# A change to a kernel

A Trainium2 kernel in raw Bass. Each change is traced through the code before it is run; then its result is given, and at the end why.

## The inputs

The reference program's inputs, by name, type and shape:

~~~text
L0_attn_x: float32 [2, 2048, 256]
L0_attn_means: float32 [8, 256]
L0_attn_prompt_weight: float32 [16, 256]
L0_attn_x_proj_weight: float32 [64, 256]
L0_attn_dt_projs_weight: float32 [256, 32]
L0_attn_dt_projs_bias: float32 [256]
L0_attn_A_logs: float32 [256, 16]
L0_attn_Ds: float32 [256]
L0_ffn_w_gate: float32 [256, 8]
L0_ffn_w1: float32 [8, 256, 512]
L0_ffn_w3: float32 [8, 256, 512]
L0_ffn_w2: float32 [8, 512, 256]
~~~

## The kernel

This version passes the check below. Parts that the changes do not touch are left out, as marked.

~~~python
from contextlib import ExitStack
import concourse.bass as bass
from concourse import mybir
F32 = mybir.dt.float32
U32 = mybir.dt.uint32
I32 = mybir.dt.int32
ALU = mybir.AluOpType
ACT = mybir.ActivationFunctionType
AX = mybir.AxisListType.X
P = 128
BATCH, LEN, D = 2, 2048, 256
TOK = BATCH * LEN
NT = TOK // P
KC = D // P
NB = 8
NS, DTR = 16, 32
NX = DTR + 2 * NS
E, H = 8, 512
HC = H // P
ROWW = D + 2
FT = (2 * TOK) // P + E - 1
FTP = FT + 1
CH = 512
NCH = TOK // CH
CPB = LEN // CH
TPC = CH // P
DG = 32
# ... lines 28 to 38 stand in the diff
            return ctx.enter_context(nc.sbuf_tensor(name, shape, dt))
        def sem(name):
# ... lines 41 to 43 left out
        xs_d = dram("xs_d", [TOK, ROWW])
        xe_d = dram("xe_d", [FTP * P, ROWW])
        bc_d = dram("bc_d", [NCH, 2 * NS, CH])
        dd_d = dram("dd_d", [NCH * D, 2 * CH])
        acc_d = dram("acc_d", [TOK, D])
        y_d = dram("y_d", [2 * TOK + 2 * P, D])
        ring = sb("ring", [P, RING, NH, CH])
        bc = sb("bc", [P, 2, 2, NH, CH])
        late = sb("late", [P, 2 * 2 * CH + 2 * TPC * D])
        dd = late[:, 0:2048].rearrange("p (s r c) -> p s r c", s=2, r=2)
        w1 = sb("w1", [P, E * KC * H])
        w3 = sb("w3", [P, E * KC * H])
        w2x = sb("w2x", [P, NT * ROWW])
        w2 = w2x[:, 0:E * HC * D]
        row = w2x[:, :].rearrange("p (t c) -> p t c", c=ROWW)
        row_u = row.bitcast(U32)
        ya = late[:, 2048:3072].rearrange("p (t c) -> p t c", t=TPC)
        yb = late[:, 3072:4096].rearrange("p (t c) -> p t c", t=TPC)
        idb = sb("idb", [P, TPC], U32)
        ids = sb("ids", [P, NT], U32)
        state = sb("state", [P, G * NH])
        keep = sb("keep", [P, NCH])
        aneg = sb("aneg", [P, G * NH])
        ident = sb("ident", [P, P])
        fold = sb("fold", [P, DG])
        y1 = sb("y1", [P, P])
        meta = sb("meta", [P, SPI, 2])
        etab = sb("etab", [1, FTP], I32)
        pool = sb("pool", [P, 5128])
        xr = pool[:, 0:512].rearrange("p (s c) -> p s c", s=2)
        xt = pool[:, 512:1024].rearrange("p (s c) -> p s c", s=2)
# ... lines 75 to 87 stand in the diff
        dtb = sb("dtb", [1, D])
        one_row = sb("one_row", [1, CH])
        cpT = sb("cpT", [NB, NX])
        lo_c = sb("lo_c", [NB, NCH])
        hi_c = sb("hi_c", [NB, NCH])
        prob2 = sb("prob2", [P, NT])
# ... lines 94 to 154 left out
        pnat = cut(D, NS)
        xpnat = cut(D, NX)
# ... lines 157 to 175 stand in the diff
        out_ready out_put ye_put0 ye_put1 yb_put parts_in0 parts_in1 parts_in2 parts_in3 parts_in4 parts_in5 parts_in6
        parts_in7""".split()
        S = {n: sem(n) for n in names}
# ... lines 179 to 182 left out
        def apart(eng):
            eng.sem_inc(S["passed"], 1)
        def unit_index(chunk, g):
            return chunk * G + g
        @block.sync
        def _(sp):
# ... lines 189 to 191 left out
            with sp.Fori(1, NCH // 2) as i:
                for h in range(2):
                    sp.wait_ge(x_sem[h], 16 * i)
                    apart(sp)
                    sp.dma_start(xin[:, bass.ds(8 * i + 4 * h, TPC), :],
                                 x_v[bass.ds(2 * i + h, 1), :, :, :].rearrange("o p j d -> (o p) j d")).then_inc(x_sem[h], 16)
            sp.wait_ge(S["pad_ready"], 3)
            for s in range(2):
                sp.dma_start(xe_d.rearrange("(t s p) c -> s p t c", p=P, s=2)[s],
                             pad[:, s:s + 1, :].to_broadcast([P, FTP // 2, ROWW])).then_inc(S["pad_put"], 16)
            with sp.Fori(0, E) as e:
# ... lines 203 to 226 stand in the diff
                    apart(sp)
                    sp.wait_ge(S["dbu_done"], 2 * (unit_index(c, g) - 1))
                apart(sp)
                for q in range(P // DG):
                    sp.dma_start(dd[DG * q:DG * q + DG, g % 2, :, :].rearrange("p k c -> p (k c)"),
                                 dd_d[bass.ds(unit_index(c, g) * DG, DG), :]).then_inc(dd_in[g % 2], 16)
            def load_bc(c, parity):
                for q in range(P // DG):
                    for r in range(2):
                        n = r * NS + NH * q
                        src = bc_d[bass.ds(c, 1), n:n + NH, :].rearrange("o n c -> o (n c)").to_broadcast([DG, NH * CH])
                        sp.dma_start(bc[DG * q:DG * q + DG, parity, r, :, :] if isinstance(parity, int) else
                                     bc[DG * q:DG * q + DG, bass.ds(parity, 1), r, :, :], src).then_inc(S["bc_in"], 16)
            def load_w2():
                sp.wait_ge(S["xe_put1"], 16 * NT)
                sp.wait_ge(S["xe_put2"], 16 * NT)
# ... lines 243 to 273 stand in the diff
                sp.dma_start(xr[:, parity, :], v[:, 0:D]).then_inc(xr_in[parity], 16)
                sp.dma_start(meta[:, slot, :], v[:, D:ROWW]).then_inc(xr_in[parity], 16)
# ... lines 276 to 304 stand in the diff
                             w1[:, TPC * D * q:TPC * D * q + TPC * D]).then_inc(S["out_put"], 16)
            sp.wait_ge(S["bc_in"], 128 * (NCH + 1))
            sp.wait_ge(S["out_put"], 16 * NCH)
        @block.gpsimd
        def _(po):
# ... lines 310 to 351 left out
            def put_expert(j, slot, parity):
                po.wait_ge(S["ye_done"], j + 2)
                apart(po)
                po.indirect_dma_start(y_d[:, :], bass.IndirectOffsetOnAxis(ap=meta.bitcast(U32)[:, slot, 0:1], axis=0),
                                      ye[:, parity, :], None).then_inc(S[f"ye_put{parity}"], 16)
            def add_scan(c, n):
                po.wait_ge(S["yb_done"], c + 1)
                apart(po)
                po.indirect_dma_start(acc_d[:, :], bass.IndirectOffsetOnAxis(ap=idb[:, n:n + 1], axis=0), yb[:, n, :], None,
# ... lines 361 to 382 stand in the diff
        @block.scalar
        def _(ac):
            n_const = 0
            for dst, src in ((mnat, means_in), (pnat, prompt_in), (xpnat, xproj_in),
# ... lines 387 to 408 left out
            with ac.Fori(0, NCH // 2) as i:
                for h in range(2):
# ... lines 411 to 415 left out
                    for k, src in enumerate((fa[h], fb[h])):
                        ac.copy(xnT[:, h, k, :], src[:, :]).then_inc(S["ln_ev"], 1)
            ac.wait_ge(S["sqrt_v"], 1)
            ac.activation(rn, var, ACT.Sqrt, scale=float(D)).then_inc(S["sqrt_done"], 1)
            ac.wait_ge(S["gap_ready"], 1)
            ac.activation(pr, pr, ACT.Exp).then_inc(S["exp_gap"], 1)
# ... lines 422 to 451 stand in the diff
                if not (isinstance(c, int) and c == 0 and g < RING):
                    ac.wait_ge(S["sum_done"], u - RING + 1)
                for n in range(NH):
                    ins = ac.activation(ring[:, g % RING, n, :], dd[:, g % 2, 0, :], ACT.Exp,
                                        scale=aneg[:, NH * g + n:NH * g + n + 1])
                ins.then_inc(S["exp_done"], 1)
            def take_y(c, g, last=False):
                u = unit_index(c, g)
                ac.wait_ge(S["ytr_done"], u + 1)
                if not last:
# ... lines 462 to 472 stand in the diff
                u = unit_index(c, g)
# ... lines 474 to 494 stand in the diff
            def tanh(j, parity):
                ac.wait_ge(S["a_done"], j + 1)
                ac.activation(sg[:, parity, :], fa[parity][:, :], ACT.Tanh, scale=0.5).then_inc(S["tanh_done"], 1)
            def evac_ht(j):
                ac.wait_ge(S["htr_done"], j + 1)
                ac.copy(ht, pt[:, :]).then_inc(S["ht_done"], 1)
            def evac_y(j, parity, slot, before):
                ac.wait_ge(S["w2_done"], j + 1)
                ac.wait_ge(S[f"ye_put{parity}"], before)
                ac.activation(ye[:, parity, :], py[:, 0:D], ACT.Copy, scale=meta[:, slot, 1:2]).then_inc(S["ye_done"], 1)
            ac.sem_inc(S["ye_done"], 1)
# ... lines 506 to 543 stand in the diff
            def link(ins, base=0):
                chained[0] += 1
                ins.then_inc(S["chain"], 1)
                ve.wait_ge(S["chain"], base + chained[0])
            ve.memset(pad[:, :, 0:D], 0.0).then_inc(S["pad_ready"], 1)
            ve.sem_inc(S["acc_ready"], 1)
# ... lines 550 to 673 left out
            with ve.Fori(0, NCH) as q:
                x_q = xin[:, bass.ds(TPC * q, TPC), :]
                ve.wait_ge(S["acc_ready"], q + 1)
                link(ve.tensor_tensor(skip, row[:, bass.ds(TPC * q, TPC), 0:D],
                                      dsb.rearrange("p (o d) -> p o d", o=1).to_broadcast([P, TPC, D]), ALU.mult), q)
# ... lines 679 to 703 stand in the diff
                for half2 in range(2):
                    b_rows = bc[:, parity, 0, 2 * half2:2 * half2 + 2, :] if isinstance(parity, int) else \
                        bc[:, bass.ds(parity, 1), 0, 2 * half2:2 * half2 + 2, :].rearrange("p o n c -> p (o n) c")
                    if not (isinstance(c, int) and c == 0 and g == 0 and half2 == 0):
# ... lines 708 to 714 left out
                    for m in range(2):
                        n = 2 * half2 + m
                        r = ring[:, g % RING, n, :]
                        ve.tensor_tensor_scan(r, r, pb[:, CH * m:CH * m + CH], state[:, NH * g + n:NH * g + n + 1],
                                              ALU.mult, ALU.add).then_inc(S["scan_done"], 1)
# ... lines 720 to 758 stand in the diff
                ve.tensor_tensor(a, a, b2, ALU.add).then_inc(S["out_ready"], 1)
        @block.tensor
        def _(pe):
# ... lines 762 to 764 left out
            for k in range(KC):
# ... lines 766 to 770 left out
                ins = pe.transpose(pt[0:DTR, 192 + P * k:192 + P * k + P], dtnat[:, k, :], ident[:, :])
# ... lines 772 to 777 left out
            def turn_tokens(q):
# ... lines 779 to 781 left out
                for t in range(TPC):
                    pe.wait_ge(S["ln_rows"], TPC * q + t + 1)
                    for k, dst in enumerate((fa[h], fb[h])):
                        ins = pe.transpose(dst[:, P * t:P * t + P], row[:, TPC * q + t, P * k:P * k + P], ident[:, :])
                ins.then_inc(S["ln_tr"], 1)
            turn_tokens(0)
            for q in range(NCH):
# ... lines 789 to 791 left out
                for t in range(TPC):
                    col = 16 * (TPC * q + t)
                    for k in range(KC):
                        ins = pe.matmul(py[:, col:col + 16], xnT[:, q % 2, k, P * t:P * t + P], wg[:, k, :],
                                        start=(k == 0), stop=(k == KC - 1))
                ins.then_inc(S["ln_mm"], 1)
            pe.wait_ge(S["masks_ready"], 1)
            pe.wait_ge(S["pool_const"], 2)
            masks = mk.rearrange("p a t k -> p (a t k)")
# ... lines 801 to 826 stand in the diff
                pe.wait_ge(S["hc_done"], u + 1)
                if not (isinstance(c, int) and c == 0 and g == 0):
# ... lines 829 to 835 stand in the diff
                u = unit_index(c, g)
# ... lines 837 to 854 stand in the diff
                    ins = pe.transpose(pt[:, P * k:P * k + P], xr[:, parity, P * k:P * k + P], ident[:, :])
                ins.then_inc(S["xtr_done"], 1)
            def expert_of(j):
                apart(pe)
# ... lines 859 to 865 stand in the diff
                    ins.then_inc(done, 1)
            def turn_h(j, parity):
                pe.wait_ge(S["silu_done"], j + 1)
                for k in range(HC):
                    ins = pe.transpose(pt[:, P * k:P * k + P], sg[:, parity, P * k:P * k + P], ident[:, :])
                ins.then_inc(S["htr_done"], 1)
            def down(j, e):
                pe.wait_ge(S["ht_done"], j + 1)
                for k in range(HC):
                    ins = pe.matmul(py[:, 0:D], ht[:, P * k:P * k + P],
                                    w2[:, bass.ds(e * (HC * D) + D * k, D)], start=(k == 0), stop=(k == HC - 1))
                ins.then_inc(S["w2_done"], 1)
            pe.wait_ge(S["pr_de"], KC * NCH)
            pe.wait_ge(S["pr_xd"], NCH)
            pe.wait_ge(S["w13_in"], 16 * 2 * E)
            turn_x(0, 0, 32)
# ... lines 882 to 923 stand in the diff
def kernel(**inputs):
    import numpy as _np
# ... lines 926 to 941 left out
~~~

## The check

Each version is built for the chip and then run in the instruction-level simulator with its race detector on. The run must end, and the outputs must be finite and agree with the reference within bounds. A version can fail by a data race, a semaphore race, a deadlock, NaN or inf, wrong values, a read of memory that it has not written, or a refusal by the build. The simulator fills memory that was never written with NaN and refuses most reads of bytes that still belong to an earlier tile. The race detector takes semaphore waits and drains, with what follows from them, as order. Queue order serves between TensorE's matmuls and transposes, except in the row-tile case below; on another engine it does not order a compute instruction's write after an earlier compute instruction's read, whatever the distance. It also counts as data races, when nothing orders them, two engines on one PSUM bank and 32-partition quadrant, reads included; two matmuls from different row tiles of one tiling mode into one bank and quadrant; and two Pool instructions in which different Q7 cores both read or both write the same 16 partitions, the cores being counted from each operand's start partition. A wait on an engine's compute instruction covers its earlier compute instructions. Most reads of SBUF or PSUM bytes last written under another tensor's name are refused, padding included.

## Change 1, to the kernel above

~~~diff
--- before.py
+++ after.py
@@ -28,11 +28,10 @@
 G = D // DG
 NH = 4
 RING = 4
-SPI = 10
-TURNS = NCH - 1
+SPI = G
+REST = range(SPI * NCH + 1, FT)
 EPS_LN, EPS_NORM = 1e-5, 1e-12
 BIG = 3.0e38
-UNIT_OF_STEP = {0: 0, 1: 1, 2: 2, 3: 3, 5: 4, 6: 5, 7: 6, 8: 7}
 def program(nc, x_in, means_in, prompt_in, xproj_in, dtw_in, dtb_in, alog_in, ds_in, gate_in, w1_in, w3_in, w2_in, out):
     with ExitStack() as ctx:
         def sb(name, shape, dt=F32):
@@ -75,13 +74,16 @@
         sg = pool[:, 1024:2048].rearrange("p (s c) -> p s c", s=2)
         ht = pool[:, 2048:2560]
         ye = pool[:, 2560:3072].rearrange("p (s c) -> p s c", s=2)
-        xsr = pool[:, 0:TPC * ROWW].rearrange("p (t c) -> p t c", c=ROWW)
-        ut = pool[:, 1032:2056].rearrange("p (k c) -> p k c", k=KC)
-        xd = pool[:, 2056:2568]
-        el = [pool[:, 2568:3080], late[:, 3072:3584]]
-        ddst = [pool[:, 3080:4104].rearrange("p (k c) -> p k c", k=2), pool[:, 4104:5128].rearrange("p (k c) -> p k c", k=2)]
+        flat = ring[:, :, :, :].rearrange("p a b c -> p (a b c)")
+        def prep_buffers(v, el1, osort):
+            return dict(xsr=v[:, 0:TPC * ROWW].rearrange("p (t c) -> p t c", c=ROWW),
+                        ut=v[:, 1032:2056].rearrange("p (k c) -> p k c", k=KC), xd=v[:, 2056:2568], el=[v[:, 2568:3080], el1],
+                        dd=[v[:, 3080 + 1024 * h:4104 + 1024 * h].rearrange("p (k c) -> p k c", k=2) for h in range(KC)],
+                        osort=osort)
+        osort0 = sb("osort0", [NB, CH])
+        prep = [prep_buffers(pool, late[:, 3072:3584], osort0[:, :]),
+                prep_buffers(flat, flat[:, 5128:5640], flat[0:NB, 5640:6152])]
         over = late[0:NB, 3584:4096]
-        osort = sb("osort", [NB, CH])[:, :]
         iota512 = sb("iota512", [NB, CH])
         xprojT = sb("xprojT", [P, KC, NX])
         dtwT = sb("dtwT", [DTR, D])
@@ -157,19 +159,23 @@
         dtnat = cut(KC * DTR).rearrange("p (k r) -> p k r", k=KC)
         mT = cut(KC * NB).rearrange("p (k r) -> p k r", k=KC)
         pT = cut(KC * NS).rearrange("p (k r) -> p k r", k=KC)
-        skip = pool[:, 0:TPC * D].rearrange("p (t c) -> p t c", c=D)
+        skip = pool[:, 5128 - TPC * D:5128].rearrange("p (t c) -> p t c", c=D)
         def ps(name, cols):
             return ctx.enter_context(nc.psum_tensor(name, [P, cols], F32))
         pb = ps("pb", 1024)
         fa = [ps("fa0", 512), ps("fa1", 512)]
         fb = [ps("fb0", 512), ps("fb1", 512)]
+        pz = fb[1]
         pt = ps("pt", 512)
         py = ps("py", 512)
+        rows_ps = [(fa[0][:, :], fb[0][:, :]), (pb[:, 0:512], pb[:, 512:1024])]
+        x_ps = [fa[1], py]
+        delta_ps = [fb[1], pt]
         names = """passed x_in0 x_in1 const_in pad_ready pad_put w13_in w2_in ln_stats ln_sd ln_rows ln_tr ln_ev
         ln_mm acc_ready acc_put pool_const dve_const small_tr small_cp cp_ready norm_sq norm_sqrt
         norm_ready sqrt_v sqrt_done chain masks_ready ranks_ready gap_ready exp_gap probs_ready pos_ready
         ffn_pos_ready pool_step xs_put0 xs_put1 xe_put1 xe_put2 aneg_exp
-        xs_in pr_tr pr_ut pr_os pr_x pr_xd pr_dp pr_ab pr_ex pr_ln pr_de pr_du bc_put dd_put0 dd_put1 pr_ids
+        xs_in0 xs_in1 pr_tr pr_ut pr_os pr_x pr_xd pr_dp pr_ab pr_ex pr_ln pr_de pr_du bc_put0 bc_put1 dd_put00 dd_put01 dd_put10 dd_put11 pr_ids pr_re
         bc_in dd_in0 dd_in1 exp_done dbu_done scan_done keep_done h_ready hc_done sum_done y1_done ytr_done
         ya_done yb_done idb_done
         xr_in0 xr_in1 xtr_done xt_done a_done b_done tanh_done s1_done silu_done htr_done ht_done w2_done ye_done
@@ -203,24 +209,23 @@
                 for w, src in ((w1, w1_in), (w3, w3_in)):
                     sp.dma_start(w[:, bass.ds(e * (KC * H), KC * H)].rearrange("p (k h) -> p k h", k=KC),
                                  src[bass.ds(e, 1), :, :].rearrange("o (k p) h -> (o p) k h", p=P)).then_inc(S["w13_in"], 16)
+            xs_v = xs_d.rearrange("(q j p) c -> q p j c", p=P, j=TPC)
+            def load_sorted(c):
+                sp.wait_ge(S[f"xs_put{c // CPB}"], 16 * NT // BATCH)
+                if c >= 2:
+                    sp.wait_ge(S["pr_tr"], c - 1)
+                    sp.wait_ge(S["pr_ids"], c - 1)
+                sp.dma_start(prep[c % 2]["xsr"], xs_v[c]).then_inc(S[f"xs_in{c % 2}"], 16)
+            load_sorted(0)
             acc_v = acc_d.rearrange("(q j p) d -> q p j d", p=P, j=TPC)
             for q in range(NCH):
                 sp.wait_ge(S["acc_ready"], q + 2)
                 sp.dma_start(acc_v[q], xin[:, TPC * q:TPC * q + TPC, :]).then_inc(S["acc_put"], 16)
-            xs_v = xs_d.rearrange("(q j p) c -> q p j c", p=P, j=TPC)
-            def load_sorted(c):
-                sp.wait_ge(S[f"xs_put{c // CPB}"], 16 * NT // BATCH)
-                if c == 0:
-                    sp.wait_ge(S["acc_ready"], NCH + 1)
-                else:
-                    sp.wait_ge(S["pr_tr"], c)
-                    sp.wait_ge(S["pr_ids"], c)
-                sp.dma_start(xsr, xs_v[c]).then_inc(S["xs_in"], 16)
             def store_dd(c):
                 for h in range(KC):
                     sp.wait_ge(S["pr_du"], KC * c + h + 1)
                     sp.dma_start(dd_d[D * c + P * h:D * c + P * h + P, :],
-                                 ddst[h].rearrange("p k c -> p (k c)")).then_inc(S[f"dd_put{h}"], 16)
+                                 prep[c % 2]["dd"][h].rearrange("p k c -> p (k c)")).then_inc(S[f"dd_put{c % 2}{h}"], 16)
             def load_dd(c, g):
                 if not (isinstance(c, int) and c == 0 and g < 2):
                     sp.wait_ge(S["exp_done"], unit_index(c, g) - 1)
@@ -243,31 +248,25 @@
                 for e in range(E):
                     sp.dma_start(w2[:, e * HC * D:(e + 1) * HC * D].rearrange("p (k d) -> p k d", k=HC),
                                  w2_in[e].rearrange("(k p) d -> p k d", p=P)).then_inc(S["w2_in"], 16)
-            load_sorted(0)
-            store_dd(0)
-            sp.wait_ge(S["dd_put0"], 16)
-            sp.wait_ge(S["dd_put1"], 16)
-            load_dd(0, 0)
-            sp.wait_ge(S["bc_put"], 16)
-            load_bc(0, 0)
-            load_dd(0, 1)
+            sp.wait_ge(S["acc_put"], 16 * NCH)
             load_sorted(1)
-            for k in range(G):
-                if 0 < k < G - 1:
-                    load_dd(0, k + 1)
-                if k + 2 < NCH:
-                    load_sorted(k + 2)
-                if k + 1 < NCH:
-                    store_dd(k + 1)
-                if k == 3:
-                    load_w2()
-                if k == 2:
-                    sp.wait_ge(S["bc_put"], 32)
-                    sp.wait_ge(S["bc_in"], 128)
-                    load_bc(1, 1)
-            sp.wait_ge(S["dd_put0"], 16 * NCH)
-            sp.wait_ge(S["dd_put1"], 16 * NCH)
-            sp.wait_ge(S["bc_put"], 16 * NCH)
+            for c in range(NCH):
+                if c + 2 < NCH:
+                    load_sorted(c + 2)
+                store_dd(c)
+                if c == 0:
+                    sp.wait_ge(S["bc_put0"], 16)
+                    load_bc(0, 0)
+                if c == 1:
+                    sp.wait_ge(S["dd_put00"], 16)
+                    sp.wait_ge(S["dd_put01"], 16)
+                    load_dd(0, 0)
+                    load_dd(0, 1)
+            load_w2()
+            for n in range(KC * 2):
+                sp.wait_ge(S[f"dd_put{n // 2}{n % 2}"], 16 * NCH // 2)
+            for n in range(2):
+                sp.wait_ge(S[f"bc_put{n}"], 16 * NCH // 2)
             xe_v = xe_d.rearrange("(t p) c -> t p c", p=P)
             def load_tile(j, parity, slot):
                 v = xe_v[bass.ds(j, 1), :, :].rearrange("o p c -> (o p) c")
@@ -276,29 +275,44 @@
             sp.wait_ge(S["pr_du"], KC * NCH)
             load_tile(0, 0, 0)
             load_tile(1, 1, 1)
-            with sp.Fori(0, TURNS) as i:
+            def turn(c):
                 for s in range(SPI):
-                    j = SPI * i + 1 + s
-                    k = UNIT_OF_STEP.get(s)
-                    if k is not None:
-                        load_dd(i + 1, k)
-                        if k == 3:
-                            sp.wait_ge(S["hc_done"], G * (i + 1))
+                    if not (isinstance(c, int) and s < 2):
+                        load_dd(c, s)
+                    if s == 3:
+                        if not isinstance(c, int):
+                            sp.wait_ge(S["hc_done"], G * c)
                             apart(sp)
-                            sp.wait_ge(S["bc_in"], 128 * (i + 2))
+                        sp.wait_ge(S["bc_in"], 128 * (c + 1))
+                        if not isinstance(c, int):
                             apart(sp)
-                            load_bc((i + 2) % NCH, i % 2)
+                        load_bc((c + 1) % NCH, (c + 1) % 2)
+                    j = SPI * c + 1 + s
                     sp.wait_ge(S["xtr_done"], j)
-                    apart(sp)
+                    if not isinstance(c, int):
+                        apart(sp)
                     load_tile(j + 1, s % 2, (s + 2) % SPI)
-            sp.wait_ge(S["w2_done"], FT)
+            turn(0)
+            with sp.Fori(1, NCH) as c:
+                turn(c)
+            for j in REST:
+                if j + 1 < FT:
+                    sp.wait_ge(S["xtr_done"], j)
+                    load_tile(j + 1, (j + 1) % 2, (j + 1) % SPI)
+            def load_part(dst, src):
+                for q in range(NCH):
+                    part = slice(TPC * D * q, TPC * D * q + TPC * D)
+                    sp.dma_start(dst[:, part], src.rearrange("(p r) d -> p (r d)", p=P)[:, part]).then_inc(S[f"parts_in{q}"], 16)
+            sp.wait_ge(S["sum_done"], G * NCH)
             sp.wait_ge(S["yb_put"], 16 * (TPC * NCH + 1))
+            load_part(flat, acc_d)
+            sp.wait_ge(S["b_done"], FT)
             sp.wait_ge(S["ye_put0"], 16 * ((FT + 1) // 2 + 1))
             sp.wait_ge(S["ye_put1"], 16 * (FT // 2 + 1))
             for q in range(NCH):
-                for dst, src in ((w1, acc_d), (w3, y_d[0:TOK, :]), (w2, y_d[TOK:2 * TOK, :])):
-                    sp.dma_start(dst[:, TPC * D * q:TPC * D * q + TPC * D],
-                                 src.rearrange("(p r) d -> p (r d)", p=P)[:, TPC * D * q:TPC * D * q + TPC * D]).then_inc(S[f"parts_in{q}"], 16)
+                part = slice(TPC * D * q, TPC * D * q + TPC * D)
+                for dst, src in ((w1, y_d[0:TOK, :]), (w3, y_d[TOK:2 * TOK, :])):
+                    sp.dma_start(dst[:, part], src.rearrange("(p r) d -> p (r d)", p=P)[:, part]).then_inc(S[f"parts_in{q}"], 16)
             for q in range(NCH):
                 sp.wait_ge(S["out_ready"], 2 * q + 2)
                 sp.dma_start(out.rearrange("b (p r) d -> (b p) (r d)", p=P // BATCH)[:, TPC * D * q:TPC * D * q + TPC * D],
@@ -361,22 +375,29 @@
                                       compute_op=ALU.add).then_inc(S["yb_put"], 16)
             po.wait_ge(S["acc_put"], 16 * NCH)
             po.wait_ge(S["yb_put"], 16)
-            with po.Fori(0, TURNS) as i:
+            def turn(c):
                 for s in range(SPI):
-                    k = UNIT_OF_STEP.get(s)
-                    if k is not None:
-                        u = unit_index(i + 1, k)
-                        po.wait_ge(S["h_ready"], u + 1)
+                    po.wait_ge(S["h_ready"], unit_index(c, s) + 1)
+                    if isinstance(c, int):
+                        c_rows = bc[:, 0, 1, :, :].rearrange("p n c -> p (n c)")
+                    else:
                         apart(po)
-                        c_rows = bc[:, bass.ds((i + 1) % 2, 1), 1, :, :].rearrange("p o n c -> p (o n c)")
-                        r = ring[:, k % RING, :, :].rearrange("p n c -> p (n c)")
-                        po.tensor_tensor(r, r, c_rows, ALU.mult).then_inc(S["hc_done"], 1)
-                        if k in (3, 4, 5, 6):
-                            add_scan(i, k - 3)
-                    put_expert(SPI * i + s, s, s % 2)
+                        c_rows = bc[:, bass.ds(c % 2, 1), 1, :, :].rearrange("p o n c -> p (o n c)")
+                    r = ring[:, s % RING, :, :].rearrange("p n c -> p (n c)")
+                    po.tensor_tensor(r, r, c_rows, ALU.mult).then_inc(S["hc_done"], 1)
+                    if s in (3, 4, 5, 6) and not isinstance(c, int):
+                        add_scan(c - 1, s - 3)
+                    put_expert(SPI * c + s, s, s % 2)
+            turn(0)
+            with po.Fori(1, NCH) as c:
+                turn(c)
+            for j in REST:
+                put_expert(j - 1, (j - 1) % SPI, (j - 1) % 2)
+                if 3 <= j - REST[0]:
+                    add_scan(NCH - 1, j - REST[0] - 3)
+            for n in range(len(REST) - 3, TPC):
+                add_scan(NCH - 1, n)
             put_expert(FT - 1, (FT - 1) % SPI, (FT - 1) % 2)
-            for n in range(TPC):
-                add_scan(NCH - 1, n)
             po.wait_ge(S["yb_put"], 16 * (TPC * NCH + 1))
             po.wait_ge(S["ye_put0"], 16 * ((FT + 1) // 2 + 1))
             po.wait_ge(S["ye_put1"], 16 * (FT // 2 + 1))
@@ -422,30 +443,35 @@
             ac.activation(aneg[:, :], aneg[:, :], ACT.Exp).then_inc(S["aneg_exp"], 1)
             def take_u(c):
                 ac.wait_ge(S["pr_tr"], c + 1)
-                if c:
-                    ac.wait_ge(S["pr_x"], c)
-                    ac.wait_ge(S["pr_du"], KC * c)
+                if c >= 2:
+                    ac.wait_ge(S["pr_x"], c - 1)
+                    ac.wait_ge(S["pr_du"], KC * (c - 1))
                 for k in range(KC):
-                    ac.copy(ut[:, k, :], (fa[0], fb[0])[k][:, :]).then_inc(S["pr_ut"], 1)
-            def prepare(c):
+                    ac.copy(prep[c % 2]["ut"][:, k, :], rows_ps[c % 2][k]).then_inc(S["pr_ut"], 1)
+            def take_x(c):
+                xd = prep[c % 2]["xd"]
                 ac.wait_ge(S["pr_x"], c + 1)
-                if c:
-                    ac.wait_ge(S["bc_put"], 16 * c)
-                    ac.wait_ge(S["pr_dp"], KC * c)
-                ac.copy(xd[0:NX, :], fa[1][0:NX, :]).then_inc(S["pr_xd"], 1)
+                if c >= 2:
+                    ac.wait_ge(S[f"bc_put{c % 2}"], 16 * (c // 2))
+                    ac.wait_ge(S["pr_dp"], KC * (c - 1))
+                ac.copy(xd[0:NX, :], x_ps[c % 2][0:NX, :]).then_inc(S["pr_xd"], 1)
                 ac.wait_ge(S["pr_xd"], c + 1)
-                ac.dma_start(bc_d[c], xd[DTR:NX, :]).then_inc(S["bc_put"], 16)
+                ac.dma_start(bc_d[c], xd[DTR:NX, :]).then_inc(S[f"bc_put{c % 2}"], 16)
+            def softplus_abs(c):
                 for h in range(KC):
                     ac.wait_ge(S["pr_dp"], KC * c + h + 1)
-                    if c:
-                        ac.wait_ge(S["pr_de"], KC * (c - 1) + h + 1)
-                    ac.activation(el[h], (fb[1], pt)[h][:, :], ACT.Abs).then_inc(S["pr_ab"], 1)
+                    if c >= 2:
+                        ac.wait_ge(S["pr_de"], KC * (c - 2) + h + 1)
+                    ac.activation(prep[c % 2]["el"][h], delta_ps[h][:, :], ACT.Abs).then_inc(S["pr_ab"], 1)
+            def softplus_ln(c):
                 for h in range(KC):
+                    e = prep[c % 2]["el"][h]
                     ac.wait_ge(S["pr_ab"], KC * c + h + 1)
-                    ac.activation(el[h], el[h], ACT.Exp, scale=-1.0).then_inc(S["pr_ex"], 1)
+                    ac.activation(e, e, ACT.Exp, scale=-1.0).then_inc(S["pr_ex"], 1)
                 for h in range(KC):
+                    e = prep[c % 2]["el"][h]
                     ac.wait_ge(S["pr_ex"], KC * c + h + 1)
-                    ac.activation(el[h], el[h], ACT.Ln, bias=1.0).then_inc(S["pr_ln"], 1)
+                    ac.activation(e, e, ACT.Ln, bias=1.0).then_inc(S["pr_ln"], 1)
             def exps(c, g):
                 u = unit_index(c, g)
                 ac.wait_ge(dd_in[g % 2], 64 * (c * (G // 2) + g // 2 + 1))
@@ -462,11 +488,11 @@
                     ac.wait_ge(S["sum_done"], u + 2)
                 if g == 0 and not (isinstance(c, int) and c == 0):
                     ac.wait_ge(S["yb_done"], c)
-                ac.copy(ya[:, :, DG * g:DG * g + DG], py[:, 384:512].rearrange("p (j d) -> p j d", j=TPC)).then_inc(S["ya_done"], 1)
+                ac.copy(ya[:, :, DG * g:DG * g + DG], pz[:, 384:512].rearrange("p (j d) -> p j d", j=TPC)).then_inc(S["ya_done"], 1)
             def hand_over(c):
                 ac.wait_ge(S["ya_done"], G * (c + 1))
                 ac.wait_ge(S["yb_put"], 64 * c + 16)
-                ac.copy(idb[:, :], ids[:, bass.ds(c * TPC, TPC)]).then_inc(S["idb_done"], 1)
+                ac.copy(idb[:, :], ids[:, c * TPC:c * TPC + TPC] if isinstance(c, int) else ids[:, bass.ds(c * TPC, TPC)]).then_inc(S["idb_done"], 1)
                 ac.wait_ge(S["idb_done"], c + 1)
                 ac.copy(yb[:, :, :].rearrange("p t c -> p (t c)"), ya[:, :, :].rearrange("p t c -> p (t c)")).then_inc(S["yb_done"], 1)
             def take_sum(c, g):
@@ -474,21 +500,17 @@
                 ac.wait_ge(S["sum_done"], u + 1)
                 if not (isinstance(c, int) and c == 0 and g == 0):
                     ac.wait_ge(S["ytr_done"], u)
-                ac.copy(y1[:, :], py[:, 256:384]).then_inc(S["y1_done"], 1)
+                ac.copy(y1[:, :], pz[:, 256:384]).then_inc(S["y1_done"], 1)
             take_u(0)
-            prepare(0)
+            take_x(0)
+            for c in range(NCH):
+                if c + 1 < NCH:
+                    take_u(c + 1)
+                softplus_abs(c)
+                if c + 1 < NCH:
+                    take_x(c + 1)
+                softplus_ln(c)
             ac.wait_ge(S["aneg_exp"], 2)
-            ac.wait_ge(S["acc_put"], 16 * NCH)
-            for k in range(G):
-                if k + 1 < NCH:
-                    take_u(k + 1)
-                exps(0, k)
-                if k >= 3:
-                    take_y(0, k - 3)
-                if k >= 2:
-                    take_sum(0, k - 2)
-                if k + 1 < NCH:
-                    prepare(k + 1)
             def evac_xt(j, parity):
                 ac.wait_ge(S["xtr_done"], j + 1)
                 ac.copy(xt[:, parity, :], pt[:, 0:D]).then_inc(S["xt_done"], 1)
@@ -506,38 +528,46 @@
             evac_xt(0, 0)
             tanh(0, 0)
             evac_xt(1, 1)
-            with ac.Fori(0, TURNS) as i:
-                c = i + 1
+            for h in range(KC):
+                ac.wait_ge(S[f"dd_put1{h}"], 16 * NCH // 2)
+            def take_units(c, k):
+                if k >= 3:
+                    take_y(c, k - 3)
+                elif not (isinstance(c, int) and c == 0):
+                    take_y(c - 1, k + G - 3, last=(isinstance(c, int) and k == 2))
+                if k >= 2:
+                    if not (isinstance(c, int) and c == NCH):
+                        take_sum(c, k - 2)
+                elif not (isinstance(c, int) and c == 0):
+                    take_sum(c - 1, k + G - 2)
+            def turn(c):
                 for s in range(SPI):
-                    j = SPI * i + 1 + s
-                    k = UNIT_OF_STEP.get(s)
+                    j = SPI * c + 1 + s
                     tanh(j, (s + 1) % 2)
                     evac_ht(j - 1)
-                    if k is not None:
-                        if k >= 3:
-                            take_y(c, k - 3)
-                        else:
-                            take_y(i, k + G - 3)
-                        if k >= 2:
-                            take_sum(c, k - 2)
-                        else:
-                            take_sum(i, k + G - 2)
+                    take_units(c, s)
                     ac.wait_ge(S["b_done"], j)
                     evac_xt(j + 1, s % 2)
-                    if k is not None:
-                        exps(c, k)
-                    if k == 2:
-                        hand_over(i)
-                    evac_y(j - 1, s % 2, s, 16 * (SPI // 2 * i + s // 2 + 1))
+                    exps(c, s)
+                    if s == 2 and not isinstance(c, int):
+                        hand_over(c - 1)
+                    evac_y(j - 1, s % 2, s, 16 * (SPI // 2 * c + s // 2 + 1))
+            turn(0)
+            with ac.Fori(1, NCH) as c:
+                turn(c)
+            for j in REST:
+                tanh(j, j % 2)
+                evac_ht(j - 1)
+                if j - REST[0] < 3:
+                    take_units(NCH, j - REST[0])
+                if j + 1 < FT:
+                    ac.wait_ge(S["b_done"], j)
+                    evac_xt(j + 1, (j + 1) % 2)
+                if j - REST[0] == 2:
+                    hand_over(NCH - 1)
+                evac_y(j - 1, (j - 1) % 2, (j - 1) % SPI, 16 * ((j - 1) // 2 + 1))
             evac_ht(FT - 1)
             evac_y(FT - 1, (FT - 1) % 2, (FT - 1) % SPI, 16 * ((FT - 1) // 2 + 1))
-            c = NCH - 1
-            take_y(c, G - 3)
-            take_sum(c, G - 2)
-            take_y(c, G - 2)
-            take_sum(c, G - 1)
-            take_y(c, G - 1, last=True)
-            hand_over(c)
         @block.vector
         def _(ve):
             chained = [0]
@@ -679,25 +709,35 @@
                 ve.tensor_tensor(x_q, x_q, skip, ALU.add).then_inc(S["acc_ready"], 1)
             assert chained[0] - before_acc == 1
             chained[0] = before_acc + NCH
+            ve.wait_ge(S["acc_ready"], NCH + 1)
             ve.wait_ge(S["aneg_exp"], 1)
             ve.tensor_scalar(aneg[:, :], aneg[:, :], -1.0, None, ALU.mult).then_inc(S["aneg_exp"], 1)
             def cluster_rows(c):
+                if c >= 2:
+                    ve.wait_ge(S["pr_x"], c - 1)
                 if c:
-                    ve.wait_ge(S["pr_x"], c)
+                    ve.wait_ge(S["pr_os"], c)
+                osort = prep[c % 2]["osort"]
                 link(ve.tensor_scalar(over, iota512[:, :], hi_c[:, c:c + 1], None, ALU.is_ge))
                 ve.scalar_tensor_tensor(osort, iota512[:, :], lo_c[:, c:c + 1], over, ALU.is_ge, ALU.subtract).then_inc(S["pr_os"], 1)
             def prepare(c):
-                ve.wait_ge(S["xs_in"], 16 * (c + 1))
-                ve.tensor_copy(ids[:, TPC * c:TPC * c + TPC], xsr.bitcast(U32)[:, :, D]).then_inc(S["pr_ids"], 1)
+                ve.wait_ge(S[f"xs_in{c % 2}"], 16 * (c // 2 + 1))
+                buf = prep[c % 2]
+                ve.tensor_copy(ids[:, TPC * c:TPC * c + TPC], buf["xsr"].bitcast(U32)[:, :, D]).then_inc(S["pr_ids"], 1)
+                for h in range(KC):
+                    ve.wait_ge(S["pr_ab"], KC * c + h + 1)
+                    if c >= 2:
+                        ve.wait_ge(S[f"dd_put{c % 2}{h}"], 16 * (c // 2))
+                    ve.tensor_scalar(buf["dd"][h][:, 0, :], delta_ps[h][:, :], 0.0, None, ALU.max).then_inc(S["pr_re"], 1)
                 for h in range(KC):
                     n = KC * c + h
+                    delta, du = buf["dd"][h][:, 0, :], buf["dd"][h][:, 1, :]
                     ve.wait_ge(S["pr_ln"], n + 1)
-                    if c:
-                        ve.wait_ge(S[f"dd_put{h}"], 16 * c)
-                    ve.scalar_tensor_tensor(ddst[h][:, 0, :], (fb[1], pt)[h][:, :], 0.0, el[h], ALU.max, ALU.add).then_inc(S["pr_de"], 1)
+                    ve.wait_ge(S["pr_re"], n + 1)
+                    ve.tensor_tensor(delta, delta, buf["el"][h], ALU.add).then_inc(S["pr_de"], 1)
                     ve.wait_ge(S["pr_de"], n + 1)
                     ve.wait_ge(S["pr_ut"], KC * (c + 1))
-                    ve.tensor_tensor(ddst[h][:, 1, :], ddst[h][:, 0, :], ut[:, h, :], ALU.mult).then_inc(S["pr_du"], 1)
+                    ve.tensor_tensor(du, delta, buf["ut"][:, h, :], ALU.mult).then_inc(S["pr_du"], 1)
             def unit(c, g, parity):
                 u = unit_index(c, g)
                 ve.wait_ge(dd_in[g % 2], 64 * (c * (G // 2) + g // 2 + 1))
@@ -720,39 +760,34 @@
                 ve.wait_ge(S["scan_done"], 4 * u + 4)
                 ve.tensor_copy(state[:, NH * g:NH * g + NH], ring[:, g % RING, :, CH - 1]).then_inc(S["h_ready"], 1)
             cluster_rows(0)
-            prepare(0)
-            ve.wait_ge(S["bc_in"], 128)
-            ve.wait_ge(S["aneg_exp"], 2)
-            for k in range(G):
-                if k + 1 < NCH:
-                    cluster_rows(k + 1)
-                unit(0, k, 0)
-                r = ring[:, k % RING, :, :].rearrange("p n c -> p (n c)")
-                ve.wait_ge(S["h_ready"], k + 1)
-                ve.tensor_tensor(r, r, bc[:, 0, 1, :, :].rearrange("p n c -> p (n c)"), ALU.mult).then_inc(S["hc_done"], 1)
-                if k + 1 < NCH:
-                    prepare(k + 1)
+            for c in range(NCH):
+                if c + 1 < NCH:
+                    cluster_rows(c + 1)
+                prepare(c)
             def silu(j, parity):
                 ve.wait_ge(S["tanh_done"], j + 1)
                 s = sg[:, parity, :]
                 ve.scalar_tensor_tensor(s, s, 1.0, fa[parity][:, :], ALU.add, ALU.mult).then_inc(S["s1_done"], 1)
                 ve.wait_ge(S["s1_done"], j + 1)
                 ve.wait_ge(S["b_done"], j + 1)
-                ve.scalar_tensor_tensor(s, s, 0.5, fb[parity][:, :], ALU.mult, ALU.mult).then_inc(S["silu_done"], 1)
+                ve.scalar_tensor_tensor(s, s, 0.5, fb[0][:, :], ALU.mult, ALU.mult).then_inc(S["silu_done"], 1)
             silu(0, 0)
-            with ve.Fori(0, TURNS) as i:
-                c = i + 1
-                ve.wait_ge(S["h_ready"], G * c)
-                ve.tensor_scalar(state[:, :], state[:, :], keep[:, bass.ds(c, 1)], None, ALU.mult).then_inc(S["keep_done"], 1)
-                ve.wait_ge(S["keep_done"], c)
+            def turn(c):
+                if not isinstance(c, int):
+                    ve.wait_ge(S["h_ready"], G * c)
+                    ve.tensor_scalar(state[:, :], state[:, :], keep[:, bass.ds(c, 1)], None, ALU.mult).then_inc(S["keep_done"], 1)
+                    ve.wait_ge(S["keep_done"], c)
                 ve.wait_ge(S["bc_in"], 128 * (c + 1))
                 for s in range(SPI):
-                    silu(SPI * i + 1 + s, (s + 1) % 2)
-                    k = UNIT_OF_STEP.get(s)
-                    if k is not None:
-                        unit(c, k, (i + 1) % 2)
+                    silu(SPI * c + 1 + s, (s + 1) % 2)
+                    unit(c, s, c % 2)
+            turn(0)
+            with ve.Fori(1, NCH) as c:
+                turn(c)
+            for j in REST:
+                silu(j, j % 2)
             for q in range(NCH):
-                a, b1, b2 = [w[:, TPC * D * q:TPC * D * q + TPC * D] for w in (w1, w3, w2)]
+                a, b1, b2 = [w[:, TPC * D * q:TPC * D * q + TPC * D] for w in (w1, w3, flat)]
                 ve.wait_ge(S[f"parts_in{q}"], 48)
                 ve.tensor_tensor(a, a, b1, ALU.add).then_inc(S["out_ready"], 1)
                 ve.wait_ge(S["out_ready"], 2 * q + 1)
@@ -801,26 +836,34 @@
             pe.matmul(pb[:, 0:512], tri, masks, start=True, stop=True)
             pe.matmul(pb[:, 512:1024], ones[:, 0:P], masks, start=True, stop=True).then_inc(S["ranks_ready"], 1)
             def turn_rows(c):
-                pe.wait_ge(S["xs_in"], 16 * (c + 1))
-                pe.wait_ge(S["pr_ut"], KC * c) if c else pe.wait_ge(S["ln_ev"], 2 * NCH)
+                pe.wait_ge(S[f"xs_in{c % 2}"], 16 * (c // 2 + 1))
+                if c == 0:
+                    pe.wait_ge(S["ln_ev"], 2 * NCH)
+                elif c == 1:
+                    pe.wait_ge(S["ffn_pos_ready"], 1)
+                else:
+                    pe.wait_ge(S["pr_ut"], KC * (c - 1))
                 for t in range(TPC):
                     for k in range(KC):
-                        ins = pe.transpose((fa[0], fb[0])[k][:, P * t:P * t + P], xsr[:, t, P * k:P * k + P], ident[:, :])
+                        ins = pe.transpose(rows_ps[c % 2][k][:, P * t:P * t + P], prep[c % 2]["xsr"][:, t, P * k:P * k + P],
+                                           ident[:, :])
                 ins.then_inc(S["pr_tr"], 1)
-            def prepare(c):
+            def project(c):
+                buf = prep[c % 2]
                 pe.wait_ge(S["pr_ut"], KC * (c + 1))
                 pe.wait_ge(S["pr_os"], c + 1)
-                if c:
-                    pe.wait_ge(S["pr_xd"], c)
+                if c >= 2:
+                    pe.wait_ge(S["pr_xd"], c - 1)
+                x_out = x_ps[c % 2][0:NX, :]
                 for k in range(KC):
-                    pe.matmul(fa[1][0:NX, :], xprojT[:, k, :], ut[:, k, :], start=(k == 0), stop=False)
-                pe.matmul(fa[1][0:NX, :], cpT[:, :], osort, start=False, stop=True).then_inc(S["pr_x"], 1)
+                    pe.matmul(x_out, xprojT[:, k, :], buf["ut"][:, k, :], start=(k == 0), stop=False)
+                pe.matmul(x_out, cpT[:, :], buf["osort"], start=False, stop=True).then_inc(S["pr_x"], 1)
                 pe.wait_ge(S["pr_xd"], c + 1)
                 for h in range(KC):
                     if c:
-                        pe.wait_ge(S["pr_de"], KC * (c - 1) + h + 1)
-                    dst = (fb[1], pt)[h]
-                    pe.matmul(dst[:, :], dtwT[:, P * h:P * h + P], xd[0:DTR, :], start=True, stop=False)
+                        pe.wait_ge(S["pr_re"], KC * (c - 1) + h + 1)
+                    dst = delta_ps[h]
+                    pe.matmul(dst[:, :], dtwT[:, P * h:P * h + P], buf["xd"][0:DTR, :], start=True, stop=False)
                     pe.matmul(dst[:, :], dtb[:, P * h:P * h + P], one_row[:, :], start=False, stop=True).then_inc(S["pr_dp"], 1)
             def fold_states(c, g):
                 u = unit_index(c, g)
@@ -829,7 +872,7 @@
                     pe.wait_ge(S["y1_done"], u)
                 for n in range(NH):
                     for q in range(TPC):
-                        ins = pe.matmul(py[DG * q:DG * q + DG, 256:384], fold[:, :], ring[:, g % RING, n, P * q:P * q + P],
+                        ins = pe.matmul(pz[DG * q:DG * q + DG, 256:384], fold[:, :], ring[:, g % RING, n, P * q:P * q + P],
                                         start=(n == 0), stop=(n == NH - 1), tile_position=(0, DG * q))
                 ins.then_inc(S["sum_done"], 1)
             def turn_y(c, g):
@@ -837,18 +880,12 @@
                 pe.wait_ge(S["y1_done"], u + 1)
                 if not (isinstance(c, int) and c == 0 and g == 0):
                     pe.wait_ge(S["ya_done"], u)
-                pe.transpose(py[:, 384:512], y1[:, :], ident[:, :]).then_inc(S["ytr_done"], 1)
+                pe.transpose(pz[:, 384:512], y1[:, :], ident[:, :]).then_inc(S["ytr_done"], 1)
             turn_rows(0)
-            prepare(0)
-            for k in range(G):
-                if k + 1 < NCH:
-                    turn_rows(k + 1)
-                if k >= 3:
-                    turn_y(0, k - 3)
-                if k >= 2:
-                    fold_states(0, k - 2)
-                if k + 1 < NCH:
-                    prepare(k + 1)
+            for c in range(NCH):
+                if c + 1 < NCH:
+                    turn_rows(c + 1)
+                project(c)
             def turn_x(j, parity, landed):
                 pe.wait_ge(xr_in[parity], landed)
                 for k in range(KC):
@@ -859,7 +896,9 @@
                 return pe.value_load(etab[0:1, bass.ds(j, 1)], min_val=0, max_val=E - 1)
             def up(j, parity, e):
                 pe.wait_ge(S["xt_done"], j + 1)
-                for w, dst, done in ((w1, fa[parity], S["a_done"]), (w3, fb[parity], S["b_done"])):
+                for w, dst, done in ((w1, fa[parity], S["a_done"]), (w3, fb[0], S["b_done"])):
+                    if w is w3 and not (isinstance(j, int) and j == 0):
+                        pe.wait_ge(S["silu_done"], j)
                     for k in range(KC):
                         ins = pe.matmul(dst[:, :], xt[:, parity, P * k:P * k + P],
                                         w[:, bass.ds(e * (KC * H) + H * k, H)], start=(k == 0), stop=(k == KC - 1))
@@ -882,42 +921,49 @@
             up(0, 0, expert_of(0))
             turn_x(1, 1, 32)
             pe.wait_ge(S["w2_in"], 16 * E)
-            with pe.Fori(0, TURNS) as i:
-                c = i + 1
+            def fold_units(c, k):
+                if k >= 3:
+                    turn_y(c, k - 3)
+                elif not (isinstance(c, int) and c == 0):
+                    turn_y(c - 1, k + G - 3)
+                if k >= 2:
+                    if not (isinstance(c, int) and c == NCH):
+                        fold_states(c, k - 2)
+                elif not (isinstance(c, int) and c == 0):
+                    fold_states(c - 1, k + G - 2)
+            def turn(c):
+                e_down, e_up = expert_of(SPI * c), expert_of(SPI * c + 1)
                 for s in range(SPI):
-                    j = SPI * i + 1 + s
-                    k = UNIT_OF_STEP.get(s)
-                    e_up, e_down = expert_of(j), expert_of(j - 1)
+                    j = SPI * c + 1 + s
                     up(j, (s + 1) % 2, e_up)
                     turn_h(j - 1, s % 2)
+                    fold_units(c, s)
+                    pe.wait_ge(S["ht_done"], j)
+                    turn_x(j + 1, s % 2, 32 * (SPI // 2 * c + (s + 2) // 2 + 1))
+                    e_next = expert_of(j + 1) if s + 1 < SPI else None
                     pe.wait_ge(S["ye_done"], j)
-                    if k is not None:
-                        if k >= 3:
-                            turn_y(c, k - 3)
-                        else:
-                            turn_y(i, k + G - 3)
-                        if k >= 2:
-                            fold_states(c, k - 2)
-                        else:
-                            fold_states(i, k + G - 2)
+                    down(j - 1, e_down)
+                    e_down, e_up = e_up, e_next
+            turn(0)
+            with pe.Fori(1, NCH) as c:
+                turn(c)
+            e_down = expert_of(REST[0] - 1)
+            for j in REST:
+                e_up = expert_of(j)
+                up(j, j % 2, e_up)
+                turn_h(j - 1, (j - 1) % 2)
+                if j - REST[0] < 3:
+                    fold_units(NCH, j - REST[0])
+                if j + 1 < FT:
                     pe.wait_ge(S["ht_done"], j)
-                    turn_x(j + 1, s % 2, 32 * (SPI // 2 * i + (s + 2) // 2 + 1))
-                    if k is not None:
-                        pe.wait_ge(S["ya_done"], unit_index(c, k) - 2)
-                        pe.wait_ge(S["y1_done"], unit_index(c, k) - 1)
-                    down(j - 1, e_down)
-            pe.wait_ge(S["xt_done"], FT + 1)
-            e_last = expert_of(FT - 1)
+                    turn_x(j + 1, (j + 1) % 2, 32 * ((j + 1) // 2 + 1))
+                pe.wait_ge(S["ye_done"], j)
+                down(j - 1, e_down)
+                e_down = e_up
+            pe.wait_ge(S["ht_done"], FT - 1)
             turn_h(FT - 1, (FT - 1) % 2)
             pe.wait_ge(S["ye_done"], FT)
-            down(FT - 1, e_last)
-            c = NCH - 1
-            pe.wait_ge(S["ye_done"], FT + 1)
-            turn_y(c, G - 3)
-            fold_states(c, G - 2)
-            turn_y(c, G - 2)
-            fold_states(c, G - 1)
-            turn_y(c, G - 1)
+            down(FT - 1, e_down)
 _INS = ["L0_attn_x", "L0_attn_means", "L0_attn_prompt_weight", "L0_attn_x_proj_weight", "L0_attn_dt_projs_weight",
         "L0_attn_dt_projs_bias", "L0_attn_A_logs", "L0_attn_Ds", "L0_ffn_w_gate", "L0_ffn_w1", "L0_ffn_w3", "L0_ffn_w2"]
 _OUTS = [((BATCH, LEN, D), "float32")]
~~~

### Trace

1. The diff in order.
   - Constants: `SPI = G` = 8, `REST = range(65, 71)`; `TURNS` and `UNIT_OF_STEP` go.
   - Buffers: `flat` is the whole of `ring`. `prep[0]` lies in `pool`, `late` and `osort0`; `prep[1]` lies in `flat` (xsr 0:1032, ut 1032:2056, xd 2056:2568, el0 2568:3080, dd 3080:5128, el1 5128:5640, osort rows 0:8 of 5640:6152).
   - `skip` moves to `pool[:, 4104:5128]`; PSUM gets `pz`, `rows_ps`, `x_ps`, `delta_ps`; several semaphores split by parity.
   - SP: `load_sorted(0)` goes ahead of the acc stores, preparation becomes one loop, `turn` is unrolled for chunk 0, `load_part(flat, acc_d)` comes early.
   - Pool, ACT, VectorE, PE: preparation runs first for all 8 chunks, then `turn(0)`, a loop over 1..7, and the REST tail. Up-projections share `fb[0]`.

2. Sizes. `ring` has 4·4·512 = 8192 columns and `prep[1]` ends at 6152. The last parts use 1024·8 = 8192 columns, so `flat` holds acc_d exactly. `FT` = 64 + 7 = 71; the turns cover steps 1..64 and REST 65..70. `osort0` keeps the old 2 KiB, so the space does not grow.

3. Early `load_sorted(0)`: it writes pool 0:1032 while VectorE still writes `skip` at 4104:5128, which is disjoint. It waits for `xs_put0`. Whether an earlier setup buffer sits in pool 0:1032 is in left-out lines.
   `skip` overlaps dd[1] of `prep[0]`, written by VectorE itself after `ve.wait_ge(S["acc_ready"], NCH + 1)`. That closes it.

4. What was in `ring` during setup? `xin` has 32 token tiles of 256 columns, 8192 columns in all, and its definition is left out. The large tensors printed are ring 32 KiB, bc 32, late 16, w1 32, w3 32, w2x 33,024 bytes and pool 20,512 bytes, about 196 KiB per partition, plus the small ones. The Trainium skill gives about 208 KiB usable, so another 32 KiB does not fit and `xin` must be an alias.
   - w1 and w3 are loaded early, and w2x holds `row`, used together with `xin`.
   - bc: the old SP issued `load_bc(0, 0)` with no wait on `acc_put` in the printed chain, which makes `xin` in bc less likely.
   - ring: the old ACT waited `ac.wait_ge(S["acc_put"], 16 * NCH)` immediately before the first `exps(0, k)`, the first write of `ring`. The new SP puts `sp.wait_ge(S["acc_put"], 16 * NCH)` before `load_sorted(1)`, the first DMA into `flat`.
   Thus `xin` is likely the ring's bytes; its exact layout is unseen, and 8192 columns fill the ring whatever the layout.

5. The removed ACT wait: who now writes `flat` before or after `acc_put`?
   - `load_sorted(1)` on SP waits for it.
   - ACT `take_u(1)` waits `pr_tr` 2, from PE `turn_rows(1)`, which waits `xs_in1` 16, from the load above. Ordered.
   - ACT `take_x(1)`, `softplus_abs(1)` and VectorE's dd[1] writes follow `pr_x` 2 or `pr_dp` 3, so they are behind the same load.
   - VectorE `cluster_rows(1)` remains.

6. Run VectorE by hand. After the loop of eight `x_q` additions it waits `acc_ready` 9, which is its own completions, then `aneg_exp` 1, negates `aneg`, and runs `cluster_rows(0)` into `osort0`. Next, for c = 0, `if c + 1 < NCH: cluster_rows(c + 1)` is called ahead of `prepare(0)`. For c = 1 the `c >= 2` wait on `pr_x` is skipped; `ve.wait_ge(S["pr_os"], 1)` is VectorE's own increment. Then `over` is written through `link`, and `scalar_tensor_tensor(osort, ...)` writes `flat[0:NB, 5640:6152]`.
   Can one of those waits carry `acc_put`? `chain`, `pr_os` and `acc_ready` come from VectorE, and `aneg_exp` 1 comes from an ACT activation with no printed dependence on the acc stores. `acc_ready` tells SP that it may read; it does not report that SP has read.

7. The other side. SP runs `sp.wait_ge(S["acc_ready"], q + 2)`, then `sp.dma_start(acc_v[q], xin[:, TPC * q:TPC * q + TPC, :])`. With plain layout, columns 5640:6152 belong to q = 5 (5120:6143) and the first of q = 6. Those DMAs read partitions 0..7 of these columns. The Trainium skill gives about 2 µs fixed cost for a DMA and says that completion is known only from the full semaphore count; nothing between them and the VectorE write waits for that count. The write after read is unordered. If the write wins, eight partitions of acc_d also get the mask instead of x.

8. The mirror case for `prep[0]`: `osort0` is its own tensor, so `cluster_rows(0)` and `(2)` are clear, the latter also by `pr_x` 1. `cluster_rows(3)` waits `pr_x` 2, which is behind `load_sorted(1)`. The hole is at chunk 1 only.

9. Handover of `flat` to the scan: `exps(0, 1)` writes columns 2048:4095, over xd that `bc_put1` still reads. SP waits `bc_put1` 64 before `load_tile(0, 0, 0)`; ACT's `evac_xt(0, 0)` waits `xtr_done` 1, from PE behind `xr_in0`. Then ACT waits `dd_put1{h}` 64. Closed.

10. PSUM. `fold_states(0, 0)` writes `fb[1]`, last read by VectorE's `pr_re`; the fold follows `hc_done`, which follows VectorE's `unit(0, 0)`. `up` for w3 waits `silu_done` j before rewriting `fb[0]`, ordering it behind the `silu` read. `delta_ps` rewrites wait `pr_re`, which itself waits `pr_ab`, so both readers are covered. `turn_rows(1)` into `pb` waits `ffn_pos_ready`, whose producer is left out.

11. Tail. `load_part(flat, acc_d)` waits `sum_done` 64 and all `yb_put`, so the last ring readers are done. `parts_in{q}` reaches 48 only with all three loads. w1 and w3 are overwritten after `b_done` 71. PE's last `fold_units(NCH, 0..2)` match ACT's `take_units(NCH, 0..2)`; no cycle shows.

12. Forecast: the one open pair is the VectorE write of `prep[1]["osort"]` against the acc stores reading `xin`. It needs no particular timing for a detector that counts order, and comes before the turns. Its one assumption is that `xin` aliases `ring`, which the space and the `acc_put` waits support strongly. A data race is expected; wrong values would follow from the same hole.

Verdict before the run: it fails with a data race (chance of passing: 10 in 100).

### Result

The version failed with a data race.

~~~text
RaceCondition: Single-core race (core 0)
WRITE(ring) without proper synchronization with prior op READ(ring) that updates acc_put to 96, but this WRITE only waited on acc_put >= 0. The prior op is SDMA packets on HWDGE queue of SP (qSPDynamicHW) engines 0,1,2,3,4,5,6,7,8,9,10,11,12,13,14,15 (#32 on engine 0).
Prior Instruction I-134 :  SP DMACopy wait:S[acc_ready]>=7 out=[dt.float32@acc_d_set+655360:[[256, 128], [32768, 4], [1, 256]]] in=[dt.float32@ring_set+5120:[[8192, 128], [256, 4], [1, 256]]] queue=qSPDynamicHW mode=Copy oob_is_err=True cce_op=AluOpType.bypass single_packet=False ant_dge_precooked=True  update:S[acc_put]+=16
Current Instruction I-2496 : DVE TensorScalarPtr wait:S[chain]>=131 out=[dt.float32@ring_set+5640:[[8192, 8], [1, 512]]] in=[dt.float32@iota512_set:[[512, 8], [1, 512]], dt.float32@lo_c_set+1:[[8, 8], [1, 1]], dt.float32@late_set+3584:[[4096, 8], [1, 512]]] op0=AluOpType.is_ge reverse0=False op1=AluOpType.subtract reverse1=False apply_transpose=False is_tensor_scalar_addr=False is_scalar_tensor_tensor=True is_tensor_tensor_scan=False negate_second_output=False  update:S[pr_os]++1
~~~

## Trying a fix

Steps 6 and 7 found this fault. I-2496 is `cluster_rows(1)` on VectorE writing ring columns 5640:6152; I-134 is the q = 5 store, reading 5120:6143 and raising `acc_put` to 96. VectorE lacks an `acc_put` wait; the full 128 also covers q = 6.

~~~diff
--- before.py
+++ after.py
@@ -716,4 +716,6 @@
                 if c >= 2:
                     ve.wait_ge(S["pr_x"], c - 1)
+                if c == 1:
+                    ve.wait_ge(S["acc_put"], 16 * NCH)
                 if c:
                     ve.wait_ge(S["pr_os"], c)
~~~

VectorE now waits for all eight stores, 128 counts, before its first write into `flat`. Those stores need only `acc_ready` up to 9 and the sorted scatter, both produced before this wait, so no cycle appears. Later writers of `prep[1]` follow `load_sorted(1)`, which already waits. The remaining risk is a second fault hidden behind this one: `load_sorted(0)` moved ahead over setup bytes in `pool`, or `turn_rows(1)` in `pb`, both resting on left-out lines. Chance of passing: 77 in 100.

The patched version passed the check.

The pass confirms that one wait was missing at `cluster_rows(1)`; the patched version was not run on a chip. The patch cures the fault. It gives up an overlap: VectorE's `prepare(0)` stands behind all eight stores. A separate tensor for the second `osort` would avoid that only if it fitted: it needs 2 KiB, and the tensors printed already take about 207 of the about 208 KiB usable. In the forecast, "need only" is false: SP also passes `sp.wait_ge(S["pad_ready"], 3)` before the stores.

## Why change 1 failed

The message names the missing wait. By the Trainium skill's DMA page, only the full semaphore count means that all of a DMA's data has landed, and so that its source has been read. Before the change `osort` was a tensor of its own, so this write needed no such wait. On a chip no printed wait holds the write back either. If it came first, the rows of `acc_d` that q = 5 and q = 6 store from partitions 0 to 7 would in part receive mask values. The failing version was not run on a chip.

The trace in hindsight. Steps 6 and 7 decided it. Step 4 inferred from the printed sizes and waits, the definition of `xin` being left out, that it lies in `ring`, and step 7 assumed the plain layout; the message settles both. Three slips did not bear on the verdict: step 1 gives Pool a preparation that it does not have, step 4's "immediately before" passes over `take_u(1)`, and in step 7 the bytes at stake hold x plus `skip`, not x. Step 3's doubt about pool 0:1032 and step 10's about `ffn_pos_ready` rested on left-out lines; the patched version, with one wait added, passed the check. The same pass bears out step 9's handover and step 11's tail.

To carry over. When a change moves a scratch operand into a reused buffer, list every engine and DMA that writes the new bytes and find, for each one's first write, what orders it after the old readers' completion, such as a wait of its own, or one carried to it through other engines. A wait on the engine that issues the DMAs covers only writers that depend on what that engine does after the wait.
